# A change to a kernel

A Trainium2 kernel in Tile. Each change is traced through the code before it is run; then its result is given, and at the end why.

## The inputs

From the reference program:

~~~python
kernel_name = 'mk_conv_seq_d2_conv_nhwc256_a2aab9'
def setup_inputs(seed: int = 0):
    np.random.seed(seed)
    _w = jnp.asarray
    def _rec_inputs():
        import jax
        import jax.numpy as jnp
        _gk = jax.random.key(seed)
        x = -0.0002928 + 1 * jax.random.normal(jax.random.fold_in(_gk, 1), (4, 64, 64, 256), jnp.float32)
        return x
    x = _rec_inputs()
    def _L0_conv_setup():
        import jax, jax.numpy as jnp
        import numpy as np
        C = 256
        CQK = C // 8
        key = jax.random.key(seed)
        ks = jax.random.split(key, 8)
        B, H, W = (4, 64, 64)
        inputs = jax.random.normal(ks[0], (B, H, W, C), dtype=jnp.float32)
        s = 1.0 / np.sqrt(C)
        Wq = jax.random.normal(ks[1], (C, CQK), dtype=jnp.float32) * s
        bq = jnp.zeros((CQK,), dtype=jnp.float32)
        Wk = jax.random.normal(ks[2], (C, CQK), dtype=jnp.float32) * s
        bk = jnp.zeros((CQK,), dtype=jnp.float32)
        Wv = jax.random.normal(ks[3], (C, C), dtype=jnp.float32) * s
        bv = jnp.zeros((C,), dtype=jnp.float32)
        gamma = jnp.float32(0.7)
        return {'inputs': inputs, 'Wq': Wq, 'bq': bq, 'Wk': Wk, 'bk': bk, 'Wv': Wv, 'bv': bv, 'gamma': gamma}
    _L0_conv_all = _L0_conv_setup()
    _L0_conv_in = {k: v for k, v in _L0_conv_all.items() if k in ('Wq', 'bq', 'Wk', 'bk', 'Wv', 'bv', 'gamma', )}
    del _L0_conv_all
    def _L1_conv_setup():
        import jax, jax.numpy as jnp
        import numpy as np
        B, H, W, C = (4, 64, 64, 256)
        CQK, CV = (C // 8, C // 2)
        key = jax.random.key(seed)
        ks = jax.random.split(key, 5)
        s = lambda cin: 1.0 / np.sqrt(cin)
        return {'x': jax.random.normal(ks[0], (B, H, W, C), jnp.float32), 'Wf': jax.random.normal(ks[1], (C, CQK), jnp.float32) * s(C), 'bf': jnp.zeros((CQK,), jnp.float32), 'Wg': jax.random.normal(ks[2], (C, CQK), jnp.float32) * s(C), 'bg': jnp.zeros((CQK,), jnp.float32), 'Wh': jax.random.normal(ks[3], (C, CV), jnp.float32) * s(C), 'bh': jnp.zeros((CV,), jnp.float32), 'Wo': jax.random.normal(ks[4], (CV, C), jnp.float32) * s(CV), 'bo': jnp.zeros((C,), jnp.float32)}
    _L1_conv_all = _L1_conv_setup()
    _L1_conv_in = {k: v for k, v in _L1_conv_all.items() if k in ('Wf', 'bf', 'Wg', 'bg', 'Wh', 'bh', 'Wo', 'bo', )}
    del _L1_conv_all
    return {
        "x": x,
        "L0_conv_Wq": _L0_conv_in["Wq"],
        "L0_conv_bq": _L0_conv_in["bq"],
        "L0_conv_Wk": _L0_conv_in["Wk"],
        "L0_conv_bk": _L0_conv_in["bk"],
        "L0_conv_Wv": _L0_conv_in["Wv"],
        "L0_conv_bv": _L0_conv_in["bv"],
        "L0_conv_gamma": _L0_conv_in["gamma"],
        "L1_conv_Wf": _L1_conv_in["Wf"],
        "L1_conv_bf": _L1_conv_in["bf"],
        "L1_conv_Wg": _L1_conv_in["Wg"],
        "L1_conv_bg": _L1_conv_in["bg"],
        "L1_conv_Wh": _L1_conv_in["Wh"],
        "L1_conv_bh": _L1_conv_in["bh"],
        "L1_conv_Wo": _L1_conv_in["Wo"],
        "L1_conv_bo": _L1_conv_in["bo"],
    }
~~~

## The kernel

This version passes the check below. Parts that the changes do not touch are left out, as marked.

~~~python
from contextlib import ExitStack
import concourse.bass as bass
import concourse.tile as tile
from concourse import mybir
from concourse.masks import make_identity
from concourse._compat import with_exitstack
F32 = mybir.dt.float32
F32R = mybir.dt.float32r
I32 = mybir.dt.int32
AF = mybir.ActivationFunctionType
ALU = mybir.AluOpType
AX = mybir.AxisListType
P = 128
QB = 512
QB0 = 256
NT = QB // P
S = 32
DOWN = 2.0**-13
EPS = 2.0**-12
UP = 2.0**12
AHEAD = 3
SPLIT1 = (0, 3, 5, 8, 11, 13)
MOVED_SUMS = (0, 4, 7, 9, 12)
SUM_MIN, SUM_MAX, VALUE_MAX, GAMMA_MAX = 2.0**-64, 2.0**96, 2.0**16, 2.0**14
def general_path(tc, x, w0, w1, wo, bo, gamma, out):
    nc = tc.nc
    B, N, C = x.shape
    NCC, NB, NI = C // P, N // QB, N // (2 * P)
    D = w0[0].shape[1]
    CV = (w0[4].shape[1], w1[4].shape[1])
    with ExitStack() as ctx:
        const = ctx.enter_context(tc.tile_pool(name="g_const", bufs=1))
        data = ctx.enter_context(tc.tile_pool(name="g_data", bufs=1))
        work = ctx.enter_context(tc.tile_pool(name="g_work", bufs=2))
        ps_st = ctx.enter_context(tc.tile_pool(name="g_ps_st", bufs=2, space=bass.MemoryType.PSUM))
        ps_acc = ctx.enter_context(tc.tile_pool(name="g_ps_acc", bufs=1, space=bass.MemoryType.PSUM))
        ps_side = ctx.enter_context(tc.tile_pool(name="g_ps_side", bufs=2, space=bass.MemoryType.PSUM))
        ident = const.tile([P, P], F32, name="g_ident")
        make_identity(nc, ident)
        ones = const.tile([P, P], F32, name="g_ones")
        nc.vector.memset(ones, 1.0)
        sel = const.tile([P, P], F32, name="g_sel")
# ... lines 43 to 46 left out
        for l, (q_w, q_b, k_w, k_b, v_w, v_b) in enumerate((w0, w1)):
# ... lines 48 to 50 left out
            ):
                w_sb = const.tile([P, NCC, P], F32, name=f"g_w{what}{l}")
                nc.vector.memset(w_sb, 0.0)
                b_sb = const.tile([P, 1], F32, name=f"g_b{what}{l}")
# ... lines 55 to 61 left out
            v_sb = const.tile([P, NCC, CV[l]], F32, name=f"g_wv{l}")
            nc.sync.dma_start(v_sb, v_w.rearrange("(c p) d -> p c d", p=P))
            wv.append(v_sb)
            vb_sb = const.tile([P, CV[l]], F32, name=f"g_bv{l}")
            nc.sync.dma_start(vb_sb, v_b.partition_broadcast(P))
            bv.append(vb_sb)
        wo_sb = const.tile([P, C], F32, name="g_wo")
        nc.sync.dma_start(wo_sb, wo)
        bo_sb = const.tile([P, C], F32, name="g_bo")
        nc.sync.dma_start(bo_sb, bo.partition_broadcast(P))
        gamma_sb = const.tile([P, 1], F32, name="g_gamma")
        nc.sync.dma_start(gamma_sb, gamma.partition_broadcast(P))
        def side_psum(name):
            return ps_side.tile([P, QB], F32, tag="g_side", name=name)
        with tc.For_i(0, B, 1, name="g_images") as b:
            xT = []
            for j in range(NB):
                x_nat = work.tile([P, NT, C], F32, tag="g_x_nat", name=f"g_x_nat_{j}")
                src = x[bass.ds(b, 1), j * QB : (j + 1) * QB, :].rearrange("b (t p) c -> p (b t) c", p=P)
                nc.sync.dma_start(x_nat, src)
                xT.append(data.tile([P, NCC, QB], F32, tag="g_xT", bufs=NB, name=f"g_xT_{j}"))
# ... lines 83 to 87 left out
            for l in range(2):
                q_t, k_t, v_t = [], [], []
                for j in range(NB):
                    for dst, w_sb, b_sb, what in ((q_t, wq[l], bq[l], "q"), (k_t, wk[l], bk[l], "k")):
                        dst.append(data.tile([P, QB], F32, tag=f"g_{what}", bufs=NB, name=f"g_{what}_{l}_{j}"))
# ... lines 93 to 96 left out
                    v_t.append(data.tile([P, NT, CV[l]], F32, tag=f"g_v{l}", bufs=NB, name=f"g_v_{l}_{j}"))
# ... lines 98 to 105 left out
                for j in range(NB):
                    m8 = work.tile([P, NT, NB], F32, tag="g_m8", name=f"g_m8_{l}_{j}")
                    diag = work.tile([P, NT, P], F32, tag="g_diag", name=f"g_diag_{l}_{j}")
                    for t in range(NT):
# ... lines 110 to 116 left out
                        m = work.tile([P, 1], F32, tag="g_m", name=f"g_m_{l}_{j}_{t}")
# ... lines 118 to 122 left out
                    acc = ps_acc.tile([P, NCC, QB], F32, tag="g_acc", name=f"g_acc_{l}_{j}")
                    p_sum = work.tile([P, 2, QB], F32, tag="g_p_sum", name=f"g_p_sum_{l}_{j}")
                    for i in range(NI):
                        st = ps_st.tile([P, 2, QB], F32, tag="g_st", name=f"g_st_{l}_{j}_{i}")
# ... lines 127 to 133 left out
                        p = work.tile([P, 2, QB], F32, tag="g_p", name=f"g_p_{l}_{j}_{i}")
# ... lines 135 to 152 left out
                    r = work.tile([P, QB], F32, tag="g_r", name=f"g_r_{l}_{j}")
                    nc.vector.reciprocal(r, ps)
                    o_sb = work.tile([P, NCC, QB], F32, tag="g_o", name=f"g_o_{l}_{j}")
# ... lines 156 to 161 left out
                    y = work.tile([P, NT, C], F32, tag="g_y", name=f"g_y_{j}")
# ... lines 163 to 174 left out
def fast_path(ctx: ExitStack, tc: tile.TileContext, x, w0, w1, wo, bo, gamma, out, off):
    nc = tc.nc
    B, N, C = x.shape
    NCC = C // P
    NB = N // QB
    D = w0[0].shape[1]
    CV = (w0[4].shape[1], w1[4].shape[1])
    W = C + 2
    assert C == 2 * P and CV == (C, P) and D == 32 and N % QB == 0
    G = (4, 2)
    NQ = (N // QB0, N // QB)
    NI = (N // (G[0] * P), N // (G[1] * P))
    NS = QB0 // P
    NH = N // QB0
    split = [[l == 0 or i in SPLIT1 for i in range(NI[l])] for l in range(2)]
    V1 = NI[1] - sum(split[1])
    const = ctx.enter_context(tc.tile_pool(name="const", bufs=1))
    data = ctx.enter_context(tc.tile_pool(name="data", bufs=1))
    work = ctx.enter_context(tc.tile_pool(name="work", bufs=2))
    dram = ctx.enter_context(tc.tile_pool(name="dram", bufs=1, space=bass.MemoryType.DRAM))
    ps_main = ctx.enter_context(tc.tile_pool(name="ps_main", bufs=1, space=bass.MemoryType.PSUM))
    ps_side = ctx.enter_context(tc.tile_pool(name="ps_side", bufs=2, space=bass.MemoryType.PSUM))
    def wide(tag, name, dtype=F32):
        return work.tile([P, 2 * QB], dtype, tag=tag, bufs={"d": 1, "e": 1, "p": 3}.get(tag, 2), name=name)
    turned = {}
    def load_squares(key, tokens):
        t = work.tile([P, NCC, QB0], F32, tag="squares", bufs=2, name="squares_" + "_".join(map(str, key)))
        for c in range(NCC):
            for a in range(P // S):
                ch = c * P + a * S
                nc.sync.dma_start(
                    t[a * S : (a + 1) * S, c, :].rearrange("j (b i) -> j b i", i=S),
                    tokens[:, ch : ch + S].rearrange("(b j) i -> j b i", j=S),
                )
        turned[key] = t
    def load_half(b, h):
        if b < B and h < NH:
            load_squares((b, 0, h), x[b, h * QB0 : (h + 1) * QB0, :])
    x_nat = {}
    LEAD_BUFS = sum(split[1])
    LEAD = V1 // NS
    def load_first(h):
        if h < NH:
            x_nat[h] = []
            for n in range(h * NS, (h + 1) * NS):
                x_nat[h].append(data.tile([P, C], F32, tag="v1", bufs=V1, name=f"x_nat_{n}"))
                nc.sync.dma_start(x_nat[h][-1], x[0, n * P : (n + 1) * P, :])
    for h in range(LEAD):
        load_first(h)
    ident = const.tile([P, P], F32, name="ident")
    make_identity(nc, ident)
    ones = const.tile([P, 1], F32, name="ones")
    nc.vector.memset(ones, 1.0)
    inverse = const.tile([P, 2, B * N // P], F32, name="inverse")
    seen_v = const.tile([P, 2, B * NH], F32, name="seen_v")
    down = const.tile([P, 1], F32, name="down")
    nc.vector.memset(down, -DOWN)
    nc.vector.memset(seen_v, 0.0)
    wqk, bqk, wv = [], [], []
    bv = const.tile([P, C], F32, name="bv0")
    bv1 = const.tile([P, 1], F32, name="bv1")
    gamma_sb = const.tile([P, 1], F32, name="gamma")
    wo_sb = const.tile([P, C], F32, name="wo")
    bo_sb = const.tile([P, C], F32, name="bo")
    for l, (q_w, q_b, k_w, k_b, v_w, v_b) in enumerate((w0, w1)):
        queue = (nc.scalar, nc.gpsimd)[l]
        w_sb = work.tile([P, NCC, 2 * D], F32, tag="small", bufs=4, name=f"wqk_whole{l}")
        b_sb = const.tile([2 * D, 1], F32, name=f"bqk{l}")
# ... lines 243 to 245 left out
        w_parts = const.tile([P, NCC, 4 * D], F32R, name=f"wqk{l}")
        high, low = w_parts[:, :, : 2 * D], w_parts[:, :, 2 * D :]
# ... lines 248 to 251 left out
        v_sb = const.tile([P, NCC, CV[l]], F32, name=f"wv{l}")
# ... lines 253 to 259 left out
    def side_psum(name):
        return ps_side.tile([P, QB], F32, tag="side", name=name)
    v0 = []
    for j in range(NB):
        forms = {}
        for what, col in (("h", 1.0), ("l", 0.0), ("d", -EPS)):
            t = const.tile([P, NT, W], F32R, name=f"v0{what}_{j}")
# ... lines 267 to 270 left out
    def bias_units():
        def issue():
            nc.vector.tensor_scalar(bv, bv, gamma_sb, None, ALU.mult)
            wide_bias = work.tile([P, P], F32, tag="small", bufs=4, name="wide_bias")
            nc.vector.memset(wide_bias, 1.0)
            nc.vector.tensor_scalar(wide_bias, wide_bias, bv1, None, ALU.mult)
            ps = side_psum("ps_bias")[:, :C]
            nc.tensor.matmul(ps, wide_bias, wo_sb, start=True, stop=True)
            nc.vector.tensor_add(bo_sb, bo_sb, ps)
        return [issue]
    xT, x_parts, k_t, v_t, halves = {}, {}, {}, {}, {}
    qk_dram, x1_dram = {}, {}
    q_t, moved_sums, first_p, waiting = {}, {}, [], {}
    def transpose_unit(b, l, h):
        def issue():
            key = (b, l, h)
            lead = b == l == 0 and h % 2 == 1
            tag = "v1_parts" if lead else "xT"
            xT[key] = data.tile([P, NCC, QB0], F32, tag=tag, bufs=LEAD_BUFS if lead else 1, name=f"xT_{b}_{l}_{h}")
            if b == l == 0:
                ps = side_psum(f"psx_{h}").rearrange("p (c n) -> p c n", c=NCC)
                for c in range(NCC):
                    for t in range(NS):
                        nc.tensor.transpose(ps[:, c, t * P : (t + 1) * P], x_nat[h][t][:, c * P : (c + 1) * P], ident)
                nc.scalar.copy(xT[key], ps)
            else:
                nc.vector.transpose(
                    xT[key].rearrange("p c n -> p (c n)"), turned[key].rearrange("p c n -> p (c n)")
                )
            x_parts[key] = [
                (data if lead else work).tile(
                    [P, NCC, QB0],
                    F32R,
                    tag="v1_parts" if lead else "squares",
                    bufs=LEAD_BUFS if lead else 2,
                    name=f"x{what}_{b}_{l}_{h}",
                )
                for what in "hl"
            ]
            nc.scalar.copy(x_parts[key][0], xT[key])
            nc.vector.tensor_sub(x_parts[key][1], xT[key], x_parts[key][0].bitcast(F32))
            if b == l == 0:
                load_first(h + LEAD)
        return issue
    def project_units(b, l, h):
        key = (b, l, h)
        j, part = divmod(h, 2)
        cols = slice(part * QB0, (part + 1) * QB0)
        def qk_unit():
            ps = side_psum(f"psqk_{b}_{l}_{h}")[:, :QB0]
            for c in range(NCC):
                for n in range(2):
                    nc.tensor.matmul(
                        ps,
                        wqk[l][:, c, :],
                        x_parts[key][n][:, c, :],
                        start=(c == n == 0),
                        stop=(c == NCC - 1 and n == 1),
                    )
            whole = data.tile([2 * D, QB0], F32, tag="qk", name=f"qk_{b}_{l}_{h}")
            lead = b == l == 0 and h % 2 == 1
            parts = data.tile(
                [P, QB0],
                F32R,
                tag="v1_parts" if lead else "qk_parts",
                bufs=LEAD_BUFS if lead else 1,
                name=f"qk_parts_{b}_{l}_{h}",
            )
            top, bottom = slice(0, 2 * D), slice(2 * D, P)
            nc.scalar.copy(whole, ps[bottom, :])
            nc.vector.scalar_tensor_tensor(whole, ps[top, :], bqk[l], whole, ALU.add, ALU.add)
            nc.scalar.copy(parts[top, :], whole)
            nc.vector.tensor_sub(parts[bottom, :], whole, parts[top, :].bitcast(F32))
            if part == 0:
                qk_dram[b, l, j] = dram.tile([2, 2, D, QB], F32, name=f"qk_dram_{b}_{l}_{j}")
            nc.sync.dma_start(qk_dram[b, l, j].rearrange("h w d n -> (h w d) n")[:, cols], parts.bitcast(F32))
            halves[b, l, j] = part + 1
            if l == 0 and b > 0:
                load_half(b, h + 1)
            elif l == 1 and h == NH - 1:
                load_half(b + 1, 0)
            elif l == 1:
                load_squares((b, 1, h + 1), waiting.pop((b, h + 1)))
            if b == l == 0:
                near = parts.rearrange("(h w d) n -> h w d n", h=2, w=2)
                load_k(b, l, j, cols, near)
                if h == 0:
                    load_q(b, l, j, cols, near)
        def v_unit():
            ps = side_psum(f"psv_{b}_{l}_{h}")[:, : NS * CV[l]].rearrange("p (t c) -> p t c", c=CV[l])
            for t in range(NS):
                for c in range(NCC):
                    nc.tensor.matmul(
                        ps[:, t, :],
                        xT[key][:, c, t * P : (t + 1) * P],
                        wv[l][:, c, :],
                        start=(c == 0),
                        stop=(c == NCC - 1),
                    )
            seen = seen_v[:, l, b * NH + h : b * NH + h + 1]
            if split[l][h if l == 1 else 0]:
                if l == 0:
                    tiles = slice(part * NS, (part + 1) * NS)
                    high, low, d = (v0[j][what][:, tiles, :C] for what in ("h", "l", "d"))
                else:
                    t = data.tile([P, 3 * NS, P], F32R, tag="v1_parts", bufs=sum(split[1]), name=f"v_{b}_{h}")
                    high, low, d = (t[:, n * NS : (n + 1) * NS, :] for n in range(3))
                    v_t[b, h] = {"h": high, "l": low, "d": d}
                nc.scalar.activation(high, ps, AF.Copy, scale=1.0 - DOWN)
                nc.scalar.activation(low, ps, AF.Abs, accum_out=seen)
                nc.vector.scalar_tensor_tensor(d, high.bitcast(F32), -1.0 - EPS, ps, ALU.mult, ALU.add)
                nc.vector.scalar_tensor_tensor(low, d.bitcast(F32), UP, high.bitcast(F32), ALU.mult, ALU.add)
            else:
                v_t[b, h] = data.tile([P, G[1], P], F32, tag="v1", bufs=V1, name=f"v_{b}_{h}")
                nc.scalar.copy(v_t[b, h], ps)
                nc.scalar.activation(ps, ps, AF.Abs, accum_out=seen)
        return [transpose_unit(b, l, h), qk_unit, v_unit]
    def load_rows(dst, parts, which, order):
        for n, h in enumerate(order):
            nc.gpsimd.dma_start(dst[n * D : (n + 1) * D, :], parts[h, which])
    def load_q(b, l, j, cols=slice(0, QB), parts=None):
        if (b, l, j) not in q_t:
            q_t[b, l, j] = data.tile([P, QB], F32R, tag="q", bufs=2, name=f"q_{b}_{l}_{j}")
        parts = qk_dram[b, l, j].bitcast(F32R) if parts is None else parts
        load_rows(q_t[b, l, j][:, cols], parts, 0, (0, 0, 1, 1))
    def load_k(b, l, j, cols=slice(0, QB), parts=None):
        if (b, l, j) not in k_t:
            k_t[b, l, j] = data.tile([P, QB], F32R, tag="k", bufs=NB, name=f"k_{b}_{l}_{j}")
        parts = qk_dram[b, l, j].bitcast(F32R) if parts is None else parts
        load_rows(k_t[b, l, j][:, cols], parts, 1, (0, 1, 0, 1))
    def nothing():
        pass
    def small(name):
        return work.tile([P, C], F32, tag="small", bufs=4, name=name)
    class Step:
        def __init__(self, b, l, j, i):
            self.b, self.l, self.j, self.i = b, l, j, i
            self.first, self.last = i == 0, i == NI[l] - 1
            self.split = split[l][i]
            self.key = f"{b}_{l}_{j}_{i}"
        def scores(self):
            b, l, j, i = self.b, self.l, self.j, self.i
            n = 2 * QB // G[l]
            q0 = j * n % QB
            index = j * NI[1] + i
            tag = "pair" if l == 1 and index > 0 and index % 2 == 0 else "st"
            st = ps_main.tile([P, G[l], n], F32, tag=tag, name=f"st_{self.key}")
            for g in range(G[l]):
                kt = G[l] * i + g
                nc.tensor.matmul(
                    st[:, g, :],
                    k_t[b, l, kt // NT][:, kt % NT * P : (kt % NT + 1) * P],
                    q_t[b, l, j * n // QB][:, q0 : q0 + n],
                    start=True,
                    stop=True,
                )
            s_flat = st.rearrange("p g n -> p (g n)")
            if self.split:
                self.high = wide("t", f"high_{self.key}", F32R)
                nc.scalar.activation(self.high, s_flat, AF.Exp, bias=down)
            self.p = wide("t" if self.split and l == 1 else "p", f"p_{self.key}")
            nc.scalar.activation(self.p, s_flat, AF.Exp)
            if l == 1 and i in MOVED_SUMS:
                if i == MOVED_SUMS[0]:
                    moved_sums[b, j] = wide("e", f"p_sum_moved_{b}_{j}")
                    nc.gpsimd.dma_start(moved_sums[b, j], self.p)
                else:
                    nc.gpsimd.dma_start(moved_sums[b, j], self.p, accum_op=ALU.add)
        def cut_low(self):
            if self.split:
                self.low = wide("l", f"low_{self.key}", F32R)
                nc.vector.tensor_sub(self.low, self.p, self.high.bitcast(F32))
        def cut_both(self):
            if self.split:
                self.d = wide("d" if self.l == 0 else "l", f"d_{self.key}", F32R)
                nc.vector.scalar_tensor_tensor(
                    self.d, self.low.bitcast(F32), -UP, self.high.bitcast(F32), ALU.mult, ALU.add
                )
        def add_up(self, p_sum):
            if self.l == 0 or self.i in MOVED_SUMS:
                return
            kept = [i for i in range(NI[1]) if i not in MOVED_SUMS]
            if self.i == kept[0]:
                first_p.append(self.p)
            elif self.i == kept[1]:
                nc.vector.tensor_add(p_sum, first_p.pop(0), self.p)
            else:
                nc.vector.tensor_add(p_sum, p_sum, self.p)
        def products_first(self, acc, s, what):
            p, v, which = {
                "h": (self.high, "h", 0), "l": (self.low, "l", 0), "d": (self.d, "d", 1)
            }[what]
            width = C if what == "l" and not self.last else W
            for g in range(G[0]):
                nc.tensor.matmul(
                    acc[2 * s + which][:, :width],
                    p[:, g * QB0 + s * P : g * QB0 + (s + 1) * P],
                    v0[self.i][v][:, g, :width],
                    start=self.first and what != "l" and g == 0,
                    stop=self.last and what != "h" and g == G[0] - 1,
                )
        def products_second(self, acc, parts):
            v = v_t[self.b, self.i]
            for part in parts:
                p, v_part, which, first, last = {
                    "h": lambda: (self.high, v["h"], 0, self.i == SPLIT1[0], False),
                    "l": lambda: (self.low, v["l"], 0, False, self.i == SPLIT1[-1]),
                    "d": lambda: (self.d, v["d"], 1, False, False),
                    "whole": lambda: (self.p, v, 1, self.i == 1, self.last),
                }[part]()
                for g in range(G[1]):
                    nc.tensor.matmul(
                        acc[which],
                        v_part[:, g, :],
                        p[:, g * QB : (g + 1) * QB],
                        start=first and g == 0,
                        stop=last and g == G[1] - 1,
                    )
    def out_rows(b, j, s):
        row = j * QB0 + s * P
        return out[b, row : row + P, :]
    def end_first(b, j, acc):
        key = f"{b}_{j}"
        o = []
        for s in range(NS):
            o.append(work.tile([P, W], F32, tag="o", name=f"o_{key}_{s}"))
            nc.scalar.activation(o[s], acc[2 * s][:, :W], AF.Copy, scale=1.0 + EPS)
            nc.vector.tensor_add(o[s], o[s], acc[2 * s + 1][:, :W])
        jj, part = divmod(j, QB // QB0)
        x_old = x_res.pop((b, j))
        x_new = {}
        def residual(s):
            def issue():
                n = (b * N + j * QB0) // P + s
                g = work.tile([P, 1], F32, tag="g", name=f"g_{key}_{s}")
                nc.vector.reciprocal(inverse[:, 0, n : n + 1], o[s][:, C : C + 1])
                nc.vector.tensor_mul(g, inverse[:, 0, n : n + 1], gamma_sb)
                x_new[s] = small(f"x1_{key}_{s}")
                nc.vector.scalar_tensor_tensor(x_new[s], o[s][:, :C], g, x_old[s], ALU.mult, ALU.add)
                if part == 0 and s == 0:
                    x1_dram[b, jj] = dram.tile([QB, C], F32, name=f"x1_dram_{b}_{jj}")
                row = part * QB0 + s * P
                nc.sync.dma_start(x1_dram[b, jj][row : row + P, :], x_new[s])
                if s == NS - 1:
                    tokens = x1_dram[b, jj][part * QB0 : (part + 1) * QB0, :]
                    if j == 0:
                        load_squares((b, 1, j), tokens)
                    else:
                        waiting[b, j] = tokens
                nc.gpsimd.dma_start(out_rows(b, j, s), x_new[s], accum_op=ALU.add)
            return issue
        return [residual(0), residual(1)]
    def take_first_two(b, j, acc):
        o = []
        for h in range(QB // QB0):
            o.append(work.tile([P, W], F32, tag="o", name=f"o_{b}_{j}_{h}"))
            nc.scalar.activation(o[h][:, :QB0], acc[0][:, h * QB0 : (h + 1) * QB0], AF.Copy, scale=1.0 + EPS)
        return o
    def end_second(b, j, acc, p_sum, o):
        key = f"{b}_{j}"
        for h in range(QB // QB0):
            nc.vector.tensor_add(o[h][:, :QB0], o[h][:, :QB0], acc[1][:, h * QB0 : (h + 1) * QB0])
        sums = work.tile([P, QB], F32, tag="sums", bufs=1, name=f"sums_{key}")
        nc.vector.tensor_add(p_sum, p_sum, moved_sums[b, j])
        nc.vector.tensor_add(sums, p_sum[:, :QB], p_sum[:, QB:])
        def output(t):
            def issue():
                tok = slice(t * P, (t + 1) * P)
                ps = side_psum(f"pso_{key}_{t}")
                part = o[t // NS][:, t % NS * P : (t % NS + 1) * P]
                nc.tensor.matmul(ps[:, :C], part, wo_sb, start=True, stop=True)
                nc.tensor.matmul(ps[:, C : C + 1], sums[:, tok], ones[:, :1], start=True, stop=True)
                n = (b * N + j * QB) // P + t
                nc.vector.reciprocal(inverse[:, 1, n : n + 1], ps[:, C : C + 1])
                y = small(f"y_{key}_{t}")
                nc.scalar.activation(y, ps[:, :C], AF.Copy, scale=inverse[:, 1, n : n + 1])
                row = j * QB + t * P
                nc.gpsimd.dma_start(out[b, row : row + P, :], y, accum_op=ALU.add)
            return issue
        return [output(t) for t in range(NT)]
    def run(units):
        for u in units:
            u()
    x_res = {}
    lead = [project_units(0, 0, h) for h in range(2 * AHEAD)]
    run([u[0] for u in lead[:2]])
    for h in range(2 * AHEAD):
        run(lead[h][1:])
        run([u[0] for u in lead[h + 2 : h + 3]])
    steps = [Step(b, l, j, i) for b in range(B) for l in range(2) for j in range(NQ[l]) for i in range(NI[l])]
    steps[0].scores()
# ... lines 562 to 564 left out
    beyond.scores, beyond.split = nothing, False
    keys = [(b, l, j) for b in range(B) for l in range(2) for j in range(NB)][NB:]
    acc, p_sum, units = None, None, {}
    def plan(b, l, j, ends):
        units = {}
        def put(i, *some):
            units.setdefault(i, []).extend(some)
        if l == 0:
            if j >= 2:
                t, qk, v = project_units(b, 1, j - 2)
                put(0, t), put(4, qk), put(5, v)
            for n, u in enumerate(ends):
                put(1 + n, u)
            return units
        if j == 0:
            for n, u in enumerate(ends):
                put(1 + n, u)
            for n, h in enumerate((NH - 2, NH - 1)):
                t, qk, v = project_units(b, 1, h)
                put(6 * n, t), put(6 * n + 2, qk), put(6 * n + 3, v)
        else:
            for n, u in enumerate(ends):
                put(1 + n, u)
        if b + 1 < B:
            for h in range(NH):
                i = 12 + 7 * h - j * NI[1]
                for n, u in zip((0, 2, 3), project_units(b + 1, 0, h)):
                    if 0 <= i + n < NI[1]:
                        put(i + n, u)
        return units
    ends = bias_units()
    for n, s in enumerate(steps):
        b, l, j = s.b, s.l, s.j
        if s.first:
            units = plan(b, l, j, ends)
            acc = [ps_main.tile([P, QB], F32, tag=f"acc{a}", name=f"acc{a}_{b}_{l}_{j}") for a in range(2)]
            if l == 0:
                pair = ps_main.tile([P, 2, QB], F32, tag="pair", name=f"acc_pair_{b}_{j}")
# ... lines 603 to 622 left out
        after, later = (steps[n + k] if n + k < len(steps) else beyond for k in (1, 2))
        early = []
        if b == l == j == 0 and s.i + AHEAD < NB:
            early = [project_units(0, 0, 2 * (s.i + AHEAD) + k) for k in range(2)]
            run([u[0] for u in early])
# ... lines 628 to 630 left out
        todo = units.get(s.i, [])
        if l == 1:
            if s.last:
                o = take_first_two(b, j, acc)
            later.scores()
            run(todo)
# ... lines 637 to 642 left out
        else:
            edge = s.first or s.last
            for half, what in ((0, "h"), (0, "l"), (1, "h")) if edge else ((0, "h"), (1, "h")):
                s.products_first(acc, half, what)
            for half in () if edge else (0, 1):
                s.products_first(acc, half, "l")
            if early:
                run(early[0][1:] + early[1][1:])
            later.scores()
            run(todo)
            for half, what in ((0, "d"), (1, "l"), (1, "d")) if edge else ((0, "d"), (1, "d")):
                s.products_first(acc, half, what)
        over = (min(s.i + 2, NI[l] - 1) + 1) * G[l] // NT if j == NQ[l] - 1 else 0
        while keys and halves.get(keys[0]) == 2 and (keys[0][:2] == (b, l) or keys[0][2] < over):
            load_k(*keys.pop(0))
        if s.last:
            ends = end_first(b, j, acc) if l == 0 else end_second(b, j, acc, p_sum, o)
    run(ends)
# ... lines 661 to 665 left out
    size = const.tile([P, 1], F32, name="size")
    nc.vector.tensor_mul(size, gamma_sb, gamma_sb)
    nc.vector.tensor_scalar(size, size, GAMMA_MAX**2, None, ALU.is_le)
    low = const.tile([P, 1], F32, name="low")
    for seen, axes in ((good, AX.XY), (seen_v, AX.XY)):
# ... lines 671 to 673 left out
    count = ps_side.tile([1, 1], F32, tag="side", name="count")
    nc.tensor.matmul(count, ones, low, start=True, stop=True)
    nc.vector.tensor_copy(off, count)
def tile_two_attention_layers(tc: tile.TileContext, *args):
    nc = tc.nc
    with tc.tile_pool(name="flag", bufs=1) as pool:
        off = pool.tile([1, 1], I32, name="off")
        fast_path(tc, *args, off)
        flag = nc.values_load(off[0:1, 0:1], min_val=0, max_val=4 * P, skip_runtime_bounds_check_because="a count")
        with tc.If(flag > 0):
            general_path(tc, *args)
_INS = [
# ... lines 686 to 689 left out
def kernel(**inputs):
# ... lines 691 to 695 left out
    for name in _INS:
# ... lines 697 to 700 left out
        a[name] = nc.dram_tensor(f"in_{name}", v.shape, mybir.dt.from_np(v.dtype), kind="ExternalInput").ap()
    shape = inputs["x"].shape
    out = nc.dram_tensor("out", shape, F32, kind="ExternalOutput").ap()
# ... lines 704 to 719 left out
~~~

## The check

Each version is built for the chip and then run in the instruction-level simulator with its race detector on. The run must end, and the outputs must be finite and agree with the reference within bounds. A version can fail by a data race, a semaphore race, a deadlock, NaN or inf, wrong values, a read of memory that it has not written, or a refusal by the build. The simulator fills memory that was never written with NaN and refuses most reads of bytes that still belong to an earlier tile. Tile gives a tile its slot at its first write; tiles of one tag take their slots in the order in which the code first writes them, while other ready work may be reordered; a deadlock over slots is found when the kernel is built.

## Change 1, to the kernel above

~~~diff
--- before.py
+++ after.py
@@ -19,6 +19,8 @@
 EPS = 2.0**-12
 UP = 2.0**12
 AHEAD = 3
+OUT_AT = 1
+MANUAL_FROM = 0
 SPLIT1 = (0, 3, 5, 8, 11, 13)
 MOVED_SUMS = (0, 4, 7, 9, 12)
 SUM_MIN, SUM_MAX, VALUE_MAX, GAMMA_MAX = 2.0**-64, 2.0**96, 2.0**16, 2.0**14
@@ -278,13 +280,17 @@
             nc.tensor.matmul(ps, wide_bias, wo_sb, start=True, stop=True)
             nc.vector.tensor_add(bo_sb, bo_sb, ps)
         return [issue]
-    xT, x_parts, k_t, v_t, halves = {}, {}, {}, {}, {}
+    xT, x_parts, k_t, v_t, stored = {}, {}, {}, {}, {}
     qk_dram, x1_dram = {}, {}
     q_t, moved_sums, first_p, waiting = {}, {}, [], {}
-    def transpose_unit(b, l, h):
-        def issue():
-            key = (b, l, h)
-            lead = b == l == 0 and h % 2 == 1
+    todo = {}
+    now = [-1]
+    def put(n, *stages):
+        todo.setdefault(n, []).extend(stages)
+    def transpose_stages(b, l, h):
+        key = (b, l, h)
+        lead = b == l == 0 and h % 2 == 1
+        def turn():
             tag = "v1_parts" if lead else "xT"
             xT[key] = data.tile([P, NCC, QB0], F32, tag=tag, bufs=LEAD_BUFS if lead else 1, name=f"xT_{b}_{l}_{h}")
             if b == l == 0:
@@ -297,6 +303,7 @@
                 nc.vector.transpose(
                     xT[key].rearrange("p c n -> p (c n)"), turned[key].rearrange("p c n -> p (c n)")
                 )
+        def cut():
             x_parts[key] = [
                 (data if lead else work).tile(
                     [P, NCC, QB0],
@@ -308,83 +315,102 @@
                 for what in "hl"
             ]
             nc.scalar.copy(x_parts[key][0], xT[key])
+        def rest():
             nc.vector.tensor_sub(x_parts[key][1], xT[key], x_parts[key][0].bitcast(F32))
             if b == l == 0:
                 load_first(h + LEAD)
-        return issue
-    def project_units(b, l, h):
+        return turn, cut, rest
+    def qk_stages(b, l, h):
         key = (b, l, h)
         j, part = divmod(h, 2)
         cols = slice(part * QB0, (part + 1) * QB0)
-        def qk_unit():
-            ps = side_psum(f"psqk_{b}_{l}_{h}")[:, :QB0]
+        top, bottom = slice(0, 2 * D), slice(2 * D, P)
+        lead = b == l == 0 and h % 2 == 1
+        t = {}
+        def multiply():
+            t["ps"] = side_psum(f"psqk_{b}_{l}_{h}")[:, :QB0]
             for c in range(NCC):
                 for n in range(2):
                     nc.tensor.matmul(
-                        ps,
+                        t["ps"],
                         wqk[l][:, c, :],
                         x_parts[key][n][:, c, :],
                         start=(c == n == 0),
                         stop=(c == NCC - 1 and n == 1),
                     )
-            whole = data.tile([2 * D, QB0], F32, tag="qk", name=f"qk_{b}_{l}_{h}")
-            lead = b == l == 0 and h % 2 == 1
-            parts = data.tile(
+            if l == 0 and b > 0:
+                load_half(b, h + 1)
+            elif l == 1 and h == NH - 1:
+                load_half(b + 1, 0)
+        def take():
+            t["whole"] = data.tile([2 * D, QB0], F32, tag="qk", name=f"qk_{b}_{l}_{h}")
+            nc.scalar.copy(t["whole"], t["ps"][bottom, :])
+        def add():
+            nc.vector.scalar_tensor_tensor(t["whole"], t["ps"][top, :], bqk[l], t["whole"], ALU.add, ALU.add)
+        def cut():
+            t["parts"] = data.tile(
                 [P, QB0],
                 F32R,
                 tag="v1_parts" if lead else "qk_parts",
                 bufs=LEAD_BUFS if lead else 1,
                 name=f"qk_parts_{b}_{l}_{h}",
             )
-            top, bottom = slice(0, 2 * D), slice(2 * D, P)
-            nc.scalar.copy(whole, ps[bottom, :])
-            nc.vector.scalar_tensor_tensor(whole, ps[top, :], bqk[l], whole, ALU.add, ALU.add)
-            nc.scalar.copy(parts[top, :], whole)
-            nc.vector.tensor_sub(parts[bottom, :], whole, parts[top, :].bitcast(F32))
+            nc.scalar.copy(t["parts"][top, :], t["whole"])
+        def rest():
+            parts = t["parts"]
+            nc.vector.tensor_sub(parts[bottom, :], t["whole"], parts[top, :].bitcast(F32))
             if part == 0:
                 qk_dram[b, l, j] = dram.tile([2, 2, D, QB], F32, name=f"qk_dram_{b}_{l}_{j}")
             nc.sync.dma_start(qk_dram[b, l, j].rearrange("h w d n -> (h w d) n")[:, cols], parts.bitcast(F32))
-            halves[b, l, j] = part + 1
-            if l == 0 and b > 0:
-                load_half(b, h + 1)
-            elif l == 1 and h == NH - 1:
-                load_half(b + 1, 0)
-            elif l == 1:
-                load_squares((b, 1, h + 1), waiting.pop((b, h + 1)))
+            if part == 1:
+                stored[b, l, j] = now[0]
             if b == l == 0:
                 near = parts.rearrange("(h w d) n -> h w d n", h=2, w=2)
                 load_k(b, l, j, cols, near)
                 if h == 0:
                     load_q(b, l, j, cols, near)
-        def v_unit():
-            ps = side_psum(f"psv_{b}_{l}_{h}")[:, : NS * CV[l]].rearrange("p (t c) -> p t c", c=CV[l])
-            for t in range(NS):
+        return multiply, take, add, cut, rest
+    def v_stages(b, l, h):
+        key = (b, l, h)
+        j, part = divmod(h, 2)
+        t = {}
+        cut_v = split[l][h if l == 1 else 0]
+        def multiply():
+            t["ps"] = ps = side_psum(f"psv_{b}_{l}_{h}")[:, : NS * CV[l]].rearrange("p (t c) -> p t c", c=CV[l])
+            for n in range(NS):
                 for c in range(NCC):
                     nc.tensor.matmul(
-                        ps[:, t, :],
-                        xT[key][:, c, t * P : (t + 1) * P],
+                        ps[:, n, :],
+                        xT[key][:, c, n * P : (n + 1) * P],
                         wv[l][:, c, :],
                         start=(c == 0),
                         stop=(c == NCC - 1),
                     )
+        def take():
+            ps = t["ps"]
             seen = seen_v[:, l, b * NH + h : b * NH + h + 1]
-            if split[l][h if l == 1 else 0]:
+            if cut_v:
                 if l == 0:
                     tiles = slice(part * NS, (part + 1) * NS)
-                    high, low, d = (v0[j][what][:, tiles, :C] for what in ("h", "l", "d"))
+                    t["forms"] = [v0[j][what][:, tiles, :C] for what in ("h", "l", "d")]
                 else:
-                    t = data.tile([P, 3 * NS, P], F32R, tag="v1_parts", bufs=sum(split[1]), name=f"v_{b}_{h}")
-                    high, low, d = (t[:, n * NS : (n + 1) * NS, :] for n in range(3))
-                    v_t[b, h] = {"h": high, "l": low, "d": d}
-                nc.scalar.activation(high, ps, AF.Copy, scale=1.0 - DOWN)
-                nc.scalar.activation(low, ps, AF.Abs, accum_out=seen)
-                nc.vector.scalar_tensor_tensor(d, high.bitcast(F32), -1.0 - EPS, ps, ALU.mult, ALU.add)
-                nc.vector.scalar_tensor_tensor(low, d.bitcast(F32), UP, high.bitcast(F32), ALU.mult, ALU.add)
+                    v = data.tile([P, 3 * NS, P], F32R, tag="v1_parts", bufs=sum(split[1]), name=f"v_{b}_{h}")
+                    t["forms"] = [v[:, n * NS : (n + 1) * NS, :] for n in range(3)]
+                    v_t[b, h] = dict(zip("hld", t["forms"]))
+                nc.scalar.activation(t["forms"][0], ps, AF.Copy, scale=1.0 - DOWN)
+                nc.scalar.activation(t["forms"][1], ps, AF.Abs, accum_out=seen)
             else:
                 v_t[b, h] = data.tile([P, G[1], P], F32, tag="v1", bufs=V1, name=f"v_{b}_{h}")
                 nc.scalar.copy(v_t[b, h], ps)
                 nc.scalar.activation(ps, ps, AF.Abs, accum_out=seen)
-        return [transpose_unit(b, l, h), qk_unit, v_unit]
+        def rest():
+            if cut_v:
+                high, low, d = t["forms"]
+                nc.vector.scalar_tensor_tensor(d, high.bitcast(F32), -1.0 - EPS, t["ps"], ALU.mult, ALU.add)
+                nc.vector.scalar_tensor_tensor(low, d.bitcast(F32), UP, high.bitcast(F32), ALU.mult, ALU.add)
+        return multiply, take, rest
+    def project_stages(b, l, h):
+        return transpose_stages(b, l, h), qk_stages(b, l, h), v_stages(b, l, h)
     def load_rows(dst, parts, which, order):
         for n, h in enumerate(order):
             nc.gpsimd.dma_start(dst[n * D : (n + 1) * D, :], parts[h, which])
@@ -430,7 +456,9 @@
                 nc.scalar.activation(self.high, s_flat, AF.Exp, bias=down)
             self.p = wide("t" if self.split and l == 1 else "p", f"p_{self.key}")
             nc.scalar.activation(self.p, s_flat, AF.Exp)
-            if l == 1 and i in MOVED_SUMS:
+        def move_sum(self):
+            b, j, i = self.b, self.j, self.i
+            if self.l == 1 and i in MOVED_SUMS:
                 if i == MOVED_SUMS[0]:
                     moved_sums[b, j] = wide("e", f"p_sum_moved_{b}_{j}")
                     nc.gpsimd.dma_start(moved_sums[b, j], self.p)
@@ -489,114 +517,125 @@
     def out_rows(b, j, s):
         row = j * QB0 + s * P
         return out[b, row : row + P, :]
-    def end_first(b, j, acc):
+    def take_first(b, j, acc, o, s):
+        o.append(work.tile([P, W], F32, tag="o", name=f"o_{b}_{j}_{s}"))
+        nc.scalar.activation(o[s], acc[2 * s][:, :W], AF.Copy, scale=1.0 + EPS)
+    def end_first(b, j, acc, o, n_next):
         key = f"{b}_{j}"
-        o = []
         for s in range(NS):
-            o.append(work.tile([P, W], F32, tag="o", name=f"o_{key}_{s}"))
-            nc.scalar.activation(o[s], acc[2 * s][:, :W], AF.Copy, scale=1.0 + EPS)
             nc.vector.tensor_add(o[s], o[s], acc[2 * s + 1][:, :W])
         jj, part = divmod(j, QB // QB0)
         x_old = x_res.pop((b, j))
-        x_new = {}
         def residual(s):
             def issue():
                 n = (b * N + j * QB0) // P + s
                 g = work.tile([P, 1], F32, tag="g", name=f"g_{key}_{s}")
                 nc.vector.reciprocal(inverse[:, 0, n : n + 1], o[s][:, C : C + 1])
                 nc.vector.tensor_mul(g, inverse[:, 0, n : n + 1], gamma_sb)
-                x_new[s] = small(f"x1_{key}_{s}")
-                nc.vector.scalar_tensor_tensor(x_new[s], o[s][:, :C], g, x_old[s], ALU.mult, ALU.add)
+                x_new = small(f"x1_{key}_{s}")
+                nc.vector.scalar_tensor_tensor(x_new, o[s][:, :C], g, x_old[s], ALU.mult, ALU.add)
                 if part == 0 and s == 0:
                     x1_dram[b, jj] = dram.tile([QB, C], F32, name=f"x1_dram_{b}_{jj}")
                 row = part * QB0 + s * P
-                nc.sync.dma_start(x1_dram[b, jj][row : row + P, :], x_new[s])
-                if s == NS - 1:
-                    tokens = x1_dram[b, jj][part * QB0 : (part + 1) * QB0, :]
-                    if j == 0:
-                        load_squares((b, 1, j), tokens)
-                    else:
-                        waiting[b, j] = tokens
-                nc.gpsimd.dma_start(out_rows(b, j, s), x_new[s], accum_op=ALU.add)
+                nc.sync.dma_start(x1_dram[b, jj][row : row + P, :], x_new)
+                nc.gpsimd.dma_start(out_rows(b, j, s), x_new, accum_op=ALU.add)
             return issue
-        return [residual(0), residual(1)]
+        put(n_next + 1, residual(0))
+        put(n_next + 2, residual(1))
     def take_first_two(b, j, acc):
         o = []
         for h in range(QB // QB0):
             o.append(work.tile([P, W], F32, tag="o", name=f"o_{b}_{j}_{h}"))
             nc.scalar.activation(o[h][:, :QB0], acc[0][:, h * QB0 : (h + 1) * QB0], AF.Copy, scale=1.0 + EPS)
         return o
-    def end_second(b, j, acc, p_sum, o):
+    def end_second(b, j, acc, p_sum, o, n_next):
         key = f"{b}_{j}"
         for h in range(QB // QB0):
             nc.vector.tensor_add(o[h][:, :QB0], o[h][:, :QB0], acc[1][:, h * QB0 : (h + 1) * QB0])
         sums = work.tile([P, QB], F32, tag="sums", bufs=1, name=f"sums_{key}")
-        nc.vector.tensor_add(p_sum, p_sum, moved_sums[b, j])
         nc.vector.tensor_add(sums, p_sum[:, :QB], p_sum[:, QB:])
         def output(t):
-            def issue():
-                tok = slice(t * P, (t + 1) * P)
-                ps = side_psum(f"pso_{key}_{t}")
+            tok = slice(t * P, (t + 1) * P)
+            n = (b * N + j * QB) // P + t
+            held = {}
+            def multiply():
+                held["ps"] = ps = side_psum(f"pso_{key}_{t}")
                 part = o[t // NS][:, t % NS * P : (t % NS + 1) * P]
                 nc.tensor.matmul(ps[:, :C], part, wo_sb, start=True, stop=True)
                 nc.tensor.matmul(ps[:, C : C + 1], sums[:, tok], ones[:, :1], start=True, stop=True)
-                n = (b * N + j * QB) // P + t
-                nc.vector.reciprocal(inverse[:, 1, n : n + 1], ps[:, C : C + 1])
+            def divide():
+                nc.vector.reciprocal(inverse[:, 1, n : n + 1], held["ps"][:, C : C + 1])
+            def give():
                 y = small(f"y_{key}_{t}")
-                nc.scalar.activation(y, ps[:, :C], AF.Copy, scale=inverse[:, 1, n : n + 1])
+                nc.scalar.activation(y, held["ps"][:, :C], AF.Copy, scale=inverse[:, 1, n : n + 1])
                 row = j * QB + t * P
                 nc.gpsimd.dma_start(out[b, row : row + P, :], y, accum_op=ALU.add)
-            return issue
-        return [output(t) for t in range(NT)]
-    def run(units):
-        for u in units:
+            return multiply, divide, give
+        for t in range(NT):
+            multiply, divide, give = output(t)
+            put(n_next + OUT_AT + t, multiply)
+            put(n_next + OUT_AT + 1 + t, divide, give)
+    def run(stages):
+        for u in stages:
             u()
     x_res = {}
-    lead = [project_units(0, 0, h) for h in range(2 * AHEAD)]
-    run([u[0] for u in lead[:2]])
+    lead = [project_stages(0, 0, h) for h in range(2 * AHEAD)]
+    run([u for x in lead[:2] for u in x[0]])
     for h in range(2 * AHEAD):
-        run(lead[h][1:])
-        run([u[0] for u in lead[h + 2 : h + 3]])
+        run(lead[h][1] + lead[h][2])
+        run([u for x in lead[h + 2 : h + 3] for u in x[0]])
     steps = [Step(b, l, j, i) for b in range(B) for l in range(2) for j in range(NQ[l]) for i in range(NI[l])]
+    where = {(s.b, s.l, s.j, s.i): n for n, s in enumerate(steps)}
+    def plan(n, b, l, j):
+        if l == 0:
+            if j >= 1:
+                put(n + 5, lambda: load_squares((b, 1, j - 1), x1_rows(b, j - 1)))
+            if j >= 2:
+                (turn, cut, rest), qk, v = project_stages(b, 1, j - 2)
+                put(n, turn, cut)
+                put(n + 1, v[0], rest, v[1])
+                put(n + 3, qk[0], qk[1], v[2])
+                put(n + 4, qk[2], qk[3])
+                put(n + 5, qk[4])
+            return
+        if j == 0:
+            put(n + 2, lambda: load_squares((b, 1, NH - 1), x1_rows(b, NH - 1)))
+            for m, h in ((n, NH - 2), (n + 4, NH - 1)):
+                (turn, cut, rest), qk, v = project_stages(b, 1, h)
+                put(m, turn, cut)
+                put(m + 1, v[0], rest, v[1])
+                put(m + 2, qk[0], qk[1], v[2])
+                put(m + 3, qk[2], qk[3])
+                put(m + 4, qk[4])
+        if b + 1 < B:
+            for k in range(2):
+                m = n + (8 + 4 * k if j == 0 else 6 + 5 * k)
+                (turn, cut, rest), qk, v = project_stages(b + 1, 0, 2 * j + k)
+                put(m, turn, cut)
+                put(m + 1, v[0], rest, v[1])
+                put(m + 2, qk[0], qk[1], v[2])
+                put(m + 3, qk[2], qk[3])
+                put(m + 4, qk[4])
+    def x1_rows(b, h):
+        jj, part = divmod(h, QB // QB0)
+        return x1_dram[b, jj][part * QB0 : (part + 1) * QB0, :]
     steps[0].scores()
     steps[1].scores()
     steps[0].cut_low()
     beyond = Step(B, 1, 0, 0)
     beyond.scores, beyond.split = nothing, False
     keys = [(b, l, j) for b in range(B) for l in range(2) for j in range(NB)][NB:]
-    acc, p_sum, units = None, None, {}
-    def plan(b, l, j, ends):
-        units = {}
-        def put(i, *some):
-            units.setdefault(i, []).extend(some)
-        if l == 0:
-            if j >= 2:
-                t, qk, v = project_units(b, 1, j - 2)
-                put(0, t), put(4, qk), put(5, v)
-            for n, u in enumerate(ends):
-                put(1 + n, u)
-            return units
-        if j == 0:
-            for n, u in enumerate(ends):
-                put(1 + n, u)
-            for n, h in enumerate((NH - 2, NH - 1)):
-                t, qk, v = project_units(b, 1, h)
-                put(6 * n, t), put(6 * n + 2, qk), put(6 * n + 3, v)
-        else:
-            for n, u in enumerate(ends):
-                put(1 + n, u)
-        if b + 1 < B:
-            for h in range(NH):
-                i = 12 + 7 * h - j * NI[1]
-                for n, u in zip((0, 2, 3), project_units(b + 1, 0, h)):
-                    if 0 <= i + n < NI[1]:
-                        put(i + n, u)
-        return units
-    ends = bias_units()
+    acc, p_sum, o = None, None, []
+    put(1, *bias_units())
+    ordered = ExitStack()
     for n, s in enumerate(steps):
+        now[0] = n
         b, l, j = s.b, s.l, s.j
+        if n == MANUAL_FROM:
+            ordered.enter_context(tc.manual_schedule())
         if s.first:
-            units = plan(b, l, j, ends)
+            plan(n, b, l, j)
+            o = []
             acc = [ps_main.tile([P, QB], F32, tag=f"acc{a}", name=f"acc{a}_{b}_{l}_{j}") for a in range(2)]
             if l == 0:
                 pair = ps_main.tile([P, 2, QB], F32, tag="pair", name=f"acc_pair_{b}_{j}")
@@ -623,41 +662,45 @@
         after, later = (steps[n + k] if n + k < len(steps) else beyond for k in (1, 2))
         early = []
         if b == l == j == 0 and s.i + AHEAD < NB:
-            early = [project_units(0, 0, 2 * (s.i + AHEAD) + k) for k in range(2)]
-            run([u[0] for u in early])
+            early = [project_stages(0, 0, 2 * (s.i + AHEAD) + k) for k in range(2)]
+            run([u for x in early for u in x[0]])
+        s.move_sum()
         s.cut_both()
         after.cut_low()
         s.add_up(p_sum)
-        todo = units.get(s.i, [])
         if l == 1:
             if s.last:
+                nc.vector.tensor_add(p_sum, p_sum, moved_sums[b, j])
                 o = take_first_two(b, j, acc)
             later.scores()
-            run(todo)
+            run(todo.pop(n, []))
             behind = steps[n - 1] if not s.first and steps[n - 1].split else None
             if s.last and behind:
                 behind.products_second(acc, ("d",))
             s.products_second(acc, ("h", "l") if s.split else ("whole",))
             if not s.last and behind:
                 behind.products_second(acc, ("d",))
+            if s.last:
+                end_second(b, j, acc, p_sum, o, n + 1)
         else:
-            edge = s.first or s.last
-            for half, what in ((0, "h"), (0, "l"), (1, "h")) if edge else ((0, "h"), (1, "h")):
+            for half, what in ((0, "h"), (0, "l"), (1, "h"), (1, "l")) if s.last else ((0, "h"), (1, "h"), (0, "l"), (1, "l")):
                 s.products_first(acc, half, what)
-            for half in () if edge else (0, 1):
-                s.products_first(acc, half, "l")
+                if s.last and what == "l":
+                    take_first(b, j, acc, o, half)
             if early:
-                run(early[0][1:] + early[1][1:])
+                run([u for x in early for u in x[1] + x[2]])
             later.scores()
-            run(todo)
-            for half, what in ((0, "d"), (1, "l"), (1, "d")) if edge else ((0, "d"), (1, "d")):
-                s.products_first(acc, half, what)
+            run(todo.pop(n, []))
+            for half in (0, 1):
+                s.products_first(acc, half, "d")
+            if s.last:
+                end_first(b, j, acc, o, n + 1)
         over = (min(s.i + 2, NI[l] - 1) + 1) * G[l] // NT if j == NQ[l] - 1 else 0
-        while keys and halves.get(keys[0]) == 2 and (keys[0][:2] == (b, l) or keys[0][2] < over):
+        while keys and stored.get(keys[0], n) < n and (keys[0][:2] == (b, l) or keys[0][2] < over):
             load_k(*keys.pop(0))
-        if s.last:
-            ends = end_first(b, j, acc) if l == 0 else end_second(b, j, acc, p_sum, o)
-    run(ends)
+    for n in sorted(todo):
+        run(todo[n])
+    ordered.close()
     good = small("good").rearrange("p (l n) -> p l n", l=2)
     nc.vector.tensor_scalar(good, inverse, 1.0 / SUM_MAX, None, ALU.is_ge)
     nc.vector.tensor_scalar(inverse, inverse, 1.0 / SUM_MIN, None, ALU.is_le)
~~~

### Trace

1. Hunks in order.
 - Constants `OUT_AT = 1`, `MANUAL_FROM = 0`.
 - Units become stages: `transpose_stages` (turn, cut, rest), `qk_stages` (multiply, take, add, cut, rest), `v_stages` (multiply, take, rest). Tags: xT, squares, qk, qk_parts, v1_parts, v1, side. `halves` becomes `stored`.
 - `move_sum` leaves `scores` (tag e).
 - `take_first` is split from `end_first`, and residuals go through `put`. Outputs split into multiply, divide, give.
 - The `p_sum` plus `moved_sums` add moves ahead of `take_first_two`.
 - `plan` uses absolute step numbers, and `load_squares` for layer 1 moves into it.
 - The loop runs inside `tc.manual_schedule()`. The product order of layer 0 changes, and the `load_k` condition becomes `stored.get(keys[0], n) < n`.

2. Trip counts. N = 4096, so NQ = (16, 8), NI = (8, 16), NH = 16, V1 = 10. Layer 0 puts reach n+5 of 8 steps. Layer 1 j=0 puts reach n+16, the next j's first step. For j≥1 they reach n+11+4 = n+15. Eight j's times two halves give all 16 halves of the next image, so none is missed.

3. Does x1 exist before the squares are read? For layer 0, `end_first` of j-1 puts residuals at n+1 and n+2, and the load is at n+5. For half 15, `end_first` runs at the end of the previous step, so `residual(1)` enters list n+2 before `plan` appends `load_squares((b, 1, NH - 1), ...)`. The sync store therefore precedes the load in the trace, and Tile records the DRAM dependence. `x1_dram[b, 7]` was made by j=14. Closed.

4. Squares, two slots. Layer 0, j=2: T0 is in A; cut writes h0 to B at n; rest writes l0 to A at n+1, after turn has read T0; qk multiply reads both at n+3; T1 loads at n+5. Both slots have their last readers issued.
 In layer 1 j=0, list n+2 is residual(1), load T15, qk multiply of 14. T15 needs the slot of h14 or l14, whose reader, the matmul, is written after it. Is this a cycle? T15's writer sits on the sync queue and the reader on TensorE. That matmul needs x_parts 14, from ScalarE (n) and VectorE (n+1), plus a side bank; none of these waits for sync work behind T15. `turn` of 15 comes at n+4. With order fixed per engine this is only a wait. If the builder instead insisted on trace order across engines, it would be a slot deadlock; the printed lines do not show which holds.
 For the next image, `load_half` comes after the matmuls in multiply, at n+6, and turn is at n+8; the second loads at n+10 and turns at n+12.

5. Single-slot tags. xT: written at m, read at m+1 by v multiply and rest; the next turn is at m+4 or later. qk: taken at m+2 in layer 1, last read at m+4; the next take is at m+6. qk_parts: cut at m+3, stored at m+4, next cut at m+7. At n+4 and n+8 the list has the old `qk[4]` before the new turn. Closed.

6. Side PSUM, two banks. Layer 0: psv opens at n+1, psqk at n+3, and psv is freed at the latest by `v[2]` in that same list; `qk[2]` frees psqk at n+4. Layer 1 j=0 repeats this one step tighter. Outputs: n+2 holds div0, give0, mult1, so at most two are open; the last give is at n+5 and the next projection's turn is at n+6, its psv at n+7. No third tile is needed.

7. Tag t, two slots, layer 1, where high and p both use it. Split steps are 0, 3, 5, 8, 11, 13. At step 3 `later.scores()` is step 5. p3 is finished by cut_low at step 2 and add_up at step 3, so high5 takes its slot. p5 then needs high3's slot, read by `products_second(acc, ("h", "l"))`, which is written after on TensorE. ScalarE thus waits for TensorE.
 Does TensorE wait for ScalarE work behind p5? The list in between has, for j≥1, div1, give1, mult2; mult2 uses pso0's bank, freed by give0 at step 2. For j=0 it has no matmul. The products need high3 and low3, both already made. No cycle. Step 11 to 13 is the same: its list holds turn and cut, or `qk[2]` and `qk[3]`, without matmuls.

8. Layer 0 to layer 1. At step 6, high of (1,0,0) takes high6's slot, since its h products precede `later.scores()`. p of it needs high7's slot, so ScalarE waits for cut_both(7) on VectorE and the h products of step 7. At step 7 VectorE issues `s.cut_both()` before `after.cut_low()`, the reader of that p. TensorE runs (0,h), (0,l), (1,h); the ScalarE `take_first` of half 0 sits behind p, but (1,h) writes acc[2] while `take_first` reads acc[0]. The lines that assemble `acc` are left out; two accumulators in the printed allocation have separate banks. No cycle follows.

9. Tags p, l, d. At step n p holds n, n+1, n+2, which is three slots; at step 14 the next image takes p12's slot, at step 15 p14's, all with readers issued. low(n+1) takes low(n-1) in layer 0. In layer 1 low5 takes low3's slot and d5 takes d3's, whose products are at step 4. d in layer 0 has its products at the end of each step.

10. Does `move_sum` read p late? Moved steps 0, 4, 7, 9, 12 read p at their own step; p0's t slot is next wanted by scores(3) at step 1. The moved-sum add comes at step 15 after `add_up`; the last accumulate was at step 12, and the e slot is rewritten at the next step 0.

11. Accumulation. By the Trainium skill's PSUM page, when a group is alone in its bank its first matmul clears the bits and the rest do not. For each half h comes first with `start`, l has none, and d has its own accumulator with its own start at g=0. On the last step `take_first` follows the l products, so acc[0] and acc[2] are complete; `end_first` follows d. The added scale 1+EPS is unchanged. o has two slots; residuals finish at n+2 and outputs at n+4, before the next take.

12. `load_k`. Default n gives false until `part == 1` stores a step. (b,1,6): half 13 is stored at j=15 step 5 and loads at step 6, when `over` is 8. (b,1,7): `qk[4]` at step 8, load at the end of step 9, first scores issued at step 12. (b+1,0,7): stored at the last step of layer 1, loaded at step 0, first scores issued at step 5. In every case the read follows the load in the trace. The `load_q` call for later blocks is left out.

13. v tiles. Halves 14 and 15 of layer 1 are written at steps 1 and 5 and read at steps 14 and 15. v0 of the next image starts at step 9 of layer 1, after layer 0's products. `bias_units` goes to step 1; `sums` is rewritten only after mult3 at n+4. New names (`now`, `put`, `x1_rows`) are bound before the calls that use them. No new operand type appears.

14. Weighing. No stale read, wrong index or accumulation fault appears. The riskiest accesses are first writes whose slot is released by a later-written instruction of another engine: p of (1,0,0) at layer 0 step 6, T15, and p5. Each closes because the release does not depend on the waiting queue, most tightly by `s.cut_both()` standing before `after.cut_low()`. What remains is how the ordered schedule allots slots: a deadlock at build is the main alternative. The forecast is a pass.

Verdict before the run: it passes the check (chance of passing: 71 in 100).

### Result

The version passed the check.

## Why change 1 passed

A near version deadlocked:

~~~text
DeadlockException: Deadlock detected!
Tile pso_0_1_2_7429 (needed by I-7430, InstMatmult from kernel.py::564) is waiting for a slot of tag 'side' of pool 'ps_side' (bufs=2); all of that tag's slots are held by pso_0_1_1_7392, psqk_1_0_3_7407.
Tile p_0_1_2_5_7405 (needed by I-7406, InstActivation from kernel.py::458) is waiting for a slot of tag 't' of pool 'work' (bufs=2); all of that tag's slots are held by high_0_1_2_3_7356, high_0_1_2_5_7403.
If the tiles on a line above must be live at the same time, raise bufs= for their tag or give some of them another tag.
  line 749, in kernel: with tile.TileContext(nc) as tc:
~~~

From that version to this one:

~~~diff
--- before.py
+++ after.py
@@ -608,13 +608,13 @@
                 put(m + 3, qk[2], qk[3])
                 put(m + 4, qk[4])
-            if b + 1 < B:
-                for h in range(NH):
-                    m = n + 12 + 7 * h
-                    (turn, cut, rest), qk, v = project_stages(b + 1, 0, h)
-                    put(m, turn, cut)
-                    put(m + 1, v[0], rest, v[1])
-                    put(m + 2, qk[0], qk[1], v[2])
-                    put(m + 3, qk[2], qk[3])
-                    put(m + 4, qk[4])
+        if b + 1 < B:
+            for k in range(2):
+                m = n + (8 + 4 * k if j == 0 else 6 + 5 * k)
+                (turn, cut, rest), qk, v = project_stages(b + 1, 0, 2 * j + k)
+                put(m, turn, cut)
+                put(m + 1, v[0], rest, v[1])
+                put(m + 2, qk[0], qk[1], v[2])
+                put(m + 3, qk[2], qk[3])
+                put(m + 4, qk[4])
     def x1_rows(b, h):
         jj, part = divmod(h, QB // QB0)
~~~

The tightest place is step 3 of a later layer-1 block. There `later.scores()` asks for p of step 5 in tag 't' (two slots) while step 3's high still needs products that TensorE issues afterwards. ScalarE waits at p, so everything TensorE does before those products must need nothing that ScalarE does behind p.

The near version broke this. With `m = n + 12 + 7 * h`, half 3's `qk[0]` fell at 12 + 21 + 2 = 35, which is step 3 of block j=2. Its list was then psqk_1_0_3, its take, `v[2]` on VectorE, div1, give1, then the multiply of pso_0_1_2. The message shows both sides: pso_0_1_2 finds 'side' held by pso_0_1_1 and psqk_1_0_3, and p_0_1_2_5 finds 't' held by two highs. pso_0_1_1 is released by give1, and psqk_1_0_3 by the VectorE add of the next step, which reads what the take wrote; give1 and the take are ScalarE instructions written behind that p. That per-engine order closes the cycle is read from the code; the message names the waits and holders.

Here `8 + 4 * k if j == 0 else 6 + 5 * k` starts block j≥1's projections at step 6, after the last give at step 5. At step 3 only pso1 is open, and pso0 was freed by give0 at step 2, ahead of p. At step 11, the other two-step gap (11 to 13), the list holds no matmul. The rule comes from code and message.

On a chip. No chip run of this version is shown, and a pass in the simulator leaves that open.

The trace in hindsight. Step 7 decided it: it found ScalarE waiting on TensorE at step 3, listed "div1, give1, mult2", and closed it with pso0's bank, which is the very cycle of the near version; step 6 supplied the count of open side tiles. Step 14 named p5 but gave `s.cut_both()` as the tightest close, where the near run points to the side banks of steps 6 and 7. The recounts hold: last give at n+5, psv at n+7, step 11 without matmuls, (b,1,7) loaded after step 9. Step 4's doubt about T15 and trace order across engines is settled by the build. Step 8 rested partly on the left-out assembly of `acc`, and step 12 on a left-out `load_q` call.

To carry over. When work is moved between steps under a fixed per-engine order, list for each step where an allocation waits on a later product which PSUM tiles are still open, and check that every PSUM tile opened before that product finds a slot whose release needs nothing behind the waiting instruction on its engine.
